# A change to a kernel

A Trainium2 kernel in raw Bass. Each change is traced through the code before it is run; then its result is given, and at the end why.

## The inputs

From the reference program:

~~~python
kernel_name = 'mk_early_fusion_embed_d4_tok_img768_r4_b00562'
~~~

The reference program's inputs, by name, type and shape:

~~~text
x: float32 [16, 3, 84, 84]
x_txt: int32 [16, 77]
L0_tok_conv_w: float32 [192, 3, 16, 16]
L0_tok_conv_b: float32 [192]
L0_tok_pos_table: float32 [1024, 192]
L0_txt_token_embeddings: float32 [50257, 192]
L0_attn_position_embeds: float32 [511, 192]
L0_attn_Wq: float32 [4, 48, 192]
L0_attn_Wk: float32 [4, 48, 192]
L0_attn_bk: float32 [768]
L0_attn_Wv: float32 [4, 48, 48]
L0_attn_bv: float32 [192]
L0_attn_r_kernel: float32 [192, 12, 64]
L0_attn_r_w_bias: float32 [12, 64]
L0_attn_r_r_bias: float32 [12, 64]
L0_attn_Wo: float32 [192, 192]
L0_attn_bo: float32 [192]
L0_attn_gamma: float32 [192]
L0_attn_beta: float32 [192]
L0_ffn_slots: float32 [64, 192]
L0_ffn_scale: float32 [64]
L0_ffn_fc1_weight: float32 [64, 192, 768]
L0_ffn_fc1_bias: float32 [64, 768]
L0_ffn_fc2_weight: float32 [64, 768, 192]
L0_ffn_fc2_bias: float32 [64, 192]
L0_ffn_norm_weight: float32 [192]
L1_attn_ln1_g: float32 [192]
L1_attn_ln1_b: float32 [192]
L1_attn_in_proj_w: float32 [192, 768]
L1_attn_conv_w: float32 [384, 4]
L1_attn_conv_b: float32 [384]
L1_attn_out_proj_w: float32 [384, 192]
L1_attn_ln2_g: float32 [192]
L1_attn_ln2_b: float32 [192]
L1_attn_qkv_w: float32 [192, 576]
L1_attn_qkv_b: float32 [576]
L1_attn_attn_proj_w: float32 [192, 192]
L1_attn_attn_proj_b: float32 [192]
L1_attn_ln3_g: float32 [192]
L1_attn_ln3_b: float32 [192]
L1_attn_ffn1_w: float32 [192, 768]
L1_attn_ffn1_b: float32 [768]
L1_attn_ffn2_w: float32 [768, 192]
L1_attn_ffn2_b: float32 [192]
L1_ffn_router_w: float32 [8, 192]
L1_ffn_w1: float32 [8, 512, 192]
L1_ffn_w2: float32 [8, 192, 512]
L2_attn_w_q: float32 [192, 768]
L2_attn_w_k: float32 [192, 768]
L2_attn_w_v: float32 [192, 768]
L2_attn_w_o: float32 [768, 192]
L2_attn_b_o: float32 [192]
L2_ffn_in_weight: float32 [768, 192]
L2_ffn_in_bias: float32 [768]
L2_ffn_out_weight: float32 [768, 192]
L3_attn_W_qkv: float32 [192, 576]
L3_attn_b_qkv: float32 [576]
L3_ffn_router_w: float32 [8, 192]
L3_ffn_w1: float32 [8, 192, 768]
L3_ffn_b1: float32 [8, 768]
L3_ffn_w2: float32 [8, 768, 192]
L3_ffn_b2: float32 [8, 192]
~~~

## The kernel

This version passes the check below. Parts that the changes do not touch are left out, as marked.

~~~python
from contextlib import ExitStack, contextmanager
import numpy as np
import concourse.bass as bass
from concourse import mybir
F32 = mybir.dt.float32
I32 = mybir.dt.int32
ACT = mybir.ActivationFunctionType
ALU = mybir.AluOpType
AX = mybir.AxisListType
NB = 16
T = 102
NPATCH = 25
D = 192
KD = 96
GB = 4
NG = NB // GB
TG = GB * T
HEADS = 12
HPU = 3
UPB = HEADS // HPU
TU = HPU * T
FF = 768
FT = FF // 128
NSLOT = 64
NE = 8
# ... lines 26 to 29 left out
RING = 4
QUADS = 16
# ... lines 32 to 35 left out
ROUND = 1.5 * 2.0 ** 23
YTC = 3 * NSLOT // 2 * NB + 2 * NB
QRING = 3
TILE = 128
PICKS = 2 * NB
TILES = (2 * NB * T + NE * (TILE - 1)) // TILE
XRING, WRING, YRING, HRING = 7, 5, 4, 2
# ... lines 43 to 48 stand in the diff
W1_LOADS = 6 + 8 + 8
W2_LOADS = 8 + 6
ROW_PARTS = ((0, 96), (96, T))
STORED = NG * 2 * 2 * 16
SBANKS, TBANKS, OBANKS, XBANKS, FBANKS = (0, 1), (2, 3), (4, 5), (6, 7), (2, 3, 6, 7)
class Count:
    def __init__(self, who, notes):
        self.who, self.notes = who, notes
        self.total, self.turn, self.per = {}, {}, {}
# ... lines 58 to 60 left out
    def now(self, name):
        n = self.total.get(name, 0) + self.turn.get(name, 0)
        per = self.per.get(name, 0)
        return n + self.i * per if self.i is not None and per else n
    def one(self, name, by=1):
        self.turn[name] = self.turn.get(name, 0) + by
        return by
    def take(self, name, by=1):
        self.one(name, by)
        return self.now(name)
    def bank(self, banks):
        n = self.turns_of_banks.get(banks, 0)
        self.turns_of_banks[banks] = n + 1
        return banks[n % len(banks)]
    def first_banks(self):
        self.turns_of_banks = {}
# ... lines 77 to 79 left out
        self.turn, self.per, self.turns_of_banks = {}, {}, {}
        self.i = None
    @contextmanager
    def loop(self, engine, times):
        self._settle(1)
        key = (self.who, self.loops)
        self.loops += 1
        self.per = dict(self.notes.get(key, {}))
        with engine.Fori(0, times) as i:
            self.i = i
            yield i
            self.notes[key] = dict(self.turn)
        self._settle(times)
def build(nc, t, out, scratch, flat, notes):
# ... lines 94 to 96 left out
    with ctx:
        def sb(name, shape, dt=F32):
            return ctx.enter_context(nc.sbuf_tensor(name, shape, dt))
        sem = {}
# ... lines 101 to 103 left out
        KZ = sb("KZ", [128, 2, 6, TG])
        KT, HT = KZ[:, 0, :, :], KZ[:, 1, :, :]
        KALL = KZ[:].rearrange("p a k t -> p (a k) t")
# ... lines 107 to 111 left out
        XN = sb("XN", [T, GB, D])
        X1 = sb("X1", [T, GB, D])
        XT = sb("XT", [KD, 2, TG])
        QT = sb("QT", [128, 6, TG])
# ... lines 116 to 129 left out
        second = sb("DW1", [T, GB * NSLOT])
# ... lines 131 to 150 left out
        def load_first(engine, q):
            j, s = q % QRING, RING * q
            rows = t["fc1"][s:s + RING].rearrange("s p k f -> (p k) s f")
            engine.dma_start(FULL[j], rows[0:128]).then_inc(sem[f"fc1_loaded{j}"], 16)
# ... lines 155 to 174 left out
        HG = [flat_ht[:, j * FF:(j + 1) * FF] for j in range(HRING)]
        ONEHOT = flat_kt[0:T, 0:PICKS * TILE // 2].rearrange("p (j s) -> p j s", j=PICKS)
        NAMED = AREA[0:T, 0:PICKS * HALVES].rearrange("p (j n) -> p j n", j=PICKS)
        XS = [V[:].rearrange("p (b d) -> p b d", b=NB), SLOTS[0:T, 0:NB * D].rearrange("p (b d) -> p b d", b=NB)]
# ... lines 179 to 200 left out
        MXU, SMU, RCU = (sb(name, [T, 4, GB]) for name in ("MXU", "SMU", "RCU"))
# ... lines 202 to 264 left out
        g1 = a1(KD, 3, 2)
        b1 = a1(KD, 3, 2)
        wqkv1, wqk1 = a1(KD, 2, 3 * D), a1(KD, 2, 2 * 384)
        bqk1, bv1 = a1(128, 6), a1(T, D)
        wp1, bp1 = a1(128, 3, D), a1(T, D)
# ... lines 270 to 273 left out
        wq2, wk2, wv2 = a2(KD, 2, FF), a2(KD, 2, FF), a2(KD, 2, FF)
        wo2, bo2 = a2(128, 6, D), a2(T, D)
# ... lines 276 to 319 left out
        UNITS = GB * UPB
        STEPS = UNITS + 7
        PROJBANK = OBANKS[1]
        SCORES, VALUES = (SBANKS + XBANKS[:1], SBANKS), (OBANKS[:1] + XBANKS[1:], OBANKS[:1])
# ... lines 324 to 339 left out
        def _(sp):
            at = Count("sp", notes)
            def load(dst, src, name):
                sp.dma_start(dst, src).then_inc(sem[name], at.one(name, 16))
            sp.sem_inc(sem["pr_stored"], at.one("pr_stored", 64))
# ... lines 345 to 352 left out
            for g in range(4):
                rows = slice((g % 2) * 48, (g % 2) * 48 + 48)
# ... lines 355 to 366 left out
            with at.loop(sp, NG) as g:
                for bb in range(GB):
                    here = scratch[bass.ds(g * GB + bb, 1)].rearrange("o t n -> (o t) n")
                    sp.wait_ge(sem["pr_ready"], at.take("pr_ready"))
                    for r0, r1 in ROW_PARTS:
                        sp.dma_start(here[r0:r1], PR[bb % 2][r0:r1].rearrange("p h n -> p (h n)")
                                     ).then_inc(sem["pr_stored"], at.one("pr_stored", 16))
# ... lines 374 to 422 left out
            def load_experts(w1, n):
                sp.wait_ge(sem["experts_known"], at.take("experts_known"))
                for i in range(TILES):
# ... lines 426 to 429 left out
                    rows = w1[bass.ds(e, 1)].rearrange("o p k f -> (o p k) f")
                    all_rows, half_rows = first_weights(r, n)
                    sp.dma_start(all_rows, rows[0:128, 0:n]).then_inc(sem[f"expert_in{r}"], 16)
# ... lines 433 to 438 left out
            def load_outputs():
                for r in range(YRING):
                    sp.wait_ge(sem[f"scattered{r}"], at.take(f"scattered{r}", 16 * len(range(r, TILES, YRING))))
# ... lines 442 to 463 left out
            with at.loop(sp, NG) as g:
                sp.wait_ge(sem["out_ready"], at.take("out_ready"))
                for p0, p1 in ROW_PARTS:
                    sp.dma_start(out[p0:p1, bass.ds(g * GB, GB), :], H[p0:p1, bass.ds(g * GB, GB), :]
                                 ).then_inc(sem["out_stored"], at.one("out_stored", 16))
            sp.wait_ge(sem["out_stored"], 2 * 16 * NG)
        @block.gpsimd
        def _(pool):
            at = Count("pool", notes)
            def step(ins):
                ins.then_inc(sem["pool_step"], at.one("pool_step"))
# ... lines 475 to 495 left out
            def power(half, rows=T, width=GB):
                pool.wait_ge(sem["power_in"], at.take("power_in"))
                pool.tensor_tensor(RS[0:rows, 0:width], VE[0:rows, 0:width], expo[0:rows, half, 0:width],
                                   ALU.pow).then_inc(sem["power_out"], at.one("power_out"))
# ... lines 500 to 503 left out
            def probabilities(powers_behind=()):
                for n in range(UNITS):
# ... lines 506 to 509 left out
                    scale = RCU[:, n % 4, 0:HPU].unsqueeze(2).to_broadcast([T, HPU, T])
                    pool.tensor_tensor(p, p, scale, ALU.mult).then_inc(sem["probs_ready"], 1)
            def dispatch(g):
                for p, n, rows, name in ((CW[g % 2], g % 2, T, "combine_in"), (DP[g % 2], 2 + g % 2, NSLOT, "dispatch_in")):
                    pool.wait_ge(sem["sums_ready"], at.take("sums_ready"))
                    scale = RCU[0:rows, n, 0:GB].unsqueeze(2).to_broadcast([rows, GB, p.shape[2]])
                    pool.tensor_tensor(p, p, scale, ALU.mult).then_inc(sem[name], 1)
            powers(1)
            pool.wait_ge(sem["power_out"], at.now("power_out"))
            for half in range(2):
                pool.memset(KZ[64 - 64 * half:128 - 64 * half, half, :, :], 0.0
                            ).then_inc(sem["halves_cleared"], at.one("halves_cleared"))
# ... lines 522 to 559 left out
            pool.memset(bqk1, 0.0).then_inc(sem["area_cleared"], 1)
# ... lines 561 to 563 left out
            for k in range(2):
                for q in range(2):
                    dst = wqk1[:, k, q * 384:(q + 1) * 384].rearrange("p (j u d) -> p u j d", j=HPU, d=32)
# ... lines 567 to 569 left out
            def gate(place):
                for c in range(CT3):
                    pool.wait_ge(sem["gate_ready"], at.take("gate_ready"))
                    pool.tensor_tensor(QT[:, CT3 * place + c, :], HT[:, c, :], HT[:, 3 + c, :], ALU.mult
                                       ).then_inc(sem["gated"], at.one("gated"))
# ... lines 575 to 585 left out
            pool.memset(KZ[:], 0.0).then_inc(sem["halves_cleared"], at.one("halves_cleared"))
# ... lines 587 to 622 left out
            for r in range(YRING):
                pool.wait_ge(sem[f"scattered{r}"], 16 * len(range(r, TILES, YRING)))
            for half in range(2):
                pool.memset(KZ[64 - 64 * half:128 - 64 * half, half, :, :], 0.0
                            ).then_inc(sem["halves_cleared"], at.one("halves_cleared"))
# ... lines 628 to 634 left out
        def _(dve):
            at = Count("dve", notes)
            tt, ts, stt = dve.tensor_tensor, dve.tensor_scalar, dve.scalar_tensor_tensor
            def step(ins):
                ins.then_inc(sem["vector_step"], at.one("vector_step"))
                dve.wait_ge(sem["vector_step"], at.now("vector_step"))
            def give(ins, name):
                ins.then_inc(sem[name], at.one(name))
            def full(k):
                dve.wait_ge(sem[f"bank_full{k}"], at.take(f"bank_full{k}"))
                return psum[k]
# ... lines 646 to 648 left out
            def free(ins, k):
                ins.then_inc(sem[f"bank_free{k}"], at.one(f"bank_free{k}"))
                dve.wait_ge(sem[f"bank_free{k}"], at.now(f"bank_free{k}"))
# ... lines 652 to 654 left out
            def passed(banks, n=1):
                for _ in range(n):
                    k = at.bank(banks)
                    at.one(f"bank_full{k}")
                    at.one(f"bank_free{k}")
# ... lines 660 to 717 left out
            def inverse_sums(n):
                dve.wait_ge(sem["exp_ready"], at.take("exp_ready"))
                give(dve.reciprocal(RCU[:, n % 4, 0:HPU], SMU[:, n % 4, 0:HPU]), "sums_ready")
                dve.wait_ge(sem["sums_ready"], at.now("sums_ready"))
            def attention(dv, pos, finish, between=None):
                for s in range(STEPS + 1):
                    n = s - 6
                    if 0 <= n < UNITS and av_filled(dv, n % UPB):
                        tile, k = 3 * av_place(dv, HPU * (n % UPB))[3], VALUES[pos][fill_of(dv, n) % len(VALUES[pos])]
                        dve.wait_ge(sem["values_ready"], at.take("values_ready"))
                        src = psum[k][:, 0:3 * T].rearrange("p (k t) -> p k t", k=3)
                        give(dve.tensor_copy(OT[n // UPB % 2][:, tile:tile + 3, :], src), "values_taken")
                        dve.wait_ge(sem["values_taken"], at.now("values_taken"))
                    if s < UNITS:
                        minima(s, pos)
                    if 0 <= s - 1 < UNITS:
                        inverse_sums(s - 1)
                    for bb in range(GB):
                        if s - 1 == proj_step(bb, 2):
                            finish(bb, full(PROJBANK)[0:T, 0:D], PROJBANK)
                    if between:
                        between(s)
            def values(v, dv, bias):
                per = 2 * D // dv
                v5 = by_head(dv)
                for first in range(0, GB * HEADS, per):
                    k = at.bank(OBANKS)
                    src = full(k)[0:T, 0:per * dv].rearrange("p (h d) -> p h d", d=dv)
                    if bias is None:
                        last = dve.tensor_copy(v5[:, first:first + per, 0:dv], src)
                    else:
                        for j in range(per // HEADS):
                            last = tt(v5[:, first + j * HEADS:first + (j + 1) * HEADS, 0:dv],
                                      src[:, j * HEADS:(j + 1) * HEADS, :],
                                      bias.rearrange("p (h d) -> p h d", d=dv), ALU.add)
                    free(last, k)
            def pairs(consume):
                for first in range(0, GB, 2):
                    k = at.bank(OBANKS)
                    o = full(k)
                    last = None
                    for bb in (first, first + 1):
                        last = consume(bb, o[0:T, (bb - first) * D:(bb - first + 1) * D])
                    free(last, k)
            for k in SBANKS + OBANKS:
                dve.sem_inc(sem[f"bank_free{k}"], at.one(f"bank_free{k}"))
            dve.sem_inc(sem["pos_used"], at.one("pos_used"))
# ... lines 765 to 789 left out
            def turn_d(g, first=False):
                dve.wait_ge(sem["power_out"], at.take("power_out"))
                if first:
                    dve.wait_ge(sem["xn_taken"], at.now("xn_ready"))
# ... lines 794 to 799 left out
                dve.wait_ge(sem["xn_ready"], at.now("xn_ready"))
            def lengths_d(g):
                x = XND[g]
                for bb in range(GB):
                    last = dve.tensor_tensor_reduce(out=X1[:, bb, :], in0=x[:, bb, :], in1=x[:, bb, :],
                                                    scale=1.0, scalar=0.0, op0=ALU.mult, op1=ALU.add,
# ... lines 806 to 822 left out
            def turn_a0(g):
                dve.wait_ge(sem["power_out"], at.take("power_out"))
                dve.wait_ge(sem["xn_taken"], at.now("xn_ready"))
# ... lines 826 to 828 left out
                dve.wait_ge(sem["xn_ready"], at.now("xn_ready"))
# ... lines 830 to 916 left out
            def slot_sums(g):
                for n, rows in ((g % 2, T), (2 + g % 2, NSLOT)):
                    dve.wait_ge(sem["exp_ready"], at.take("exp_ready"))
# ... lines 920 to 960 left out
            give(ts(bqk1[:, 0:3], bqk1[:, 0:3], -0.25, None, ALU.mult), "scaled")
            def prepare_c1(g):
                layernorm(h_of(g), a_of(g))
                power(ts(VE[:], MV[:, :, 1], 1.0 + EPS, EPS * EPS, ALU.mult, ALU.add))
                dve.wait_ge(sem["xn_taken"], at.now("xn_ready"))
                for bb in range(GB):
                    last = ts(xn(bb), h_of(g)(bb), MV[:, bb, 0:1], RS[:, bb:bb + 1], ALU.subtract, ALU.mult)
                give(last, "xn_ready")
                dve.wait_ge(sem["xn_ready"], at.now("xn_ready"))
            def convolve(g):
                for c in range(CT3):
                    dve.wait_ge(sem["gated"], at.take("gated"))
                    k = at.bank(SBANKS)
                    src = full(k)[:, 0:TG].rearrange("p (b t) -> p b t", b=GB)
# ... lines 975 to 978 left out
                                 y[:, :, lag:], ALU.mult, ALU.add))
                    give(stt(y[:, :, 3:], src[:, :, :T - 3], cw1[:, c, 0:1], y[:, :, 3:],
                             ALU.mult, ALU.add), "conv_ready")
                    mark(f"bank_free{k}")
            def convolved(g):
                pairs(lambda bb, o: tt(a_of(g)(bb), a_of(g)(bb), o, ALU.add))
            def prepare_a1(g):
# ... lines 986 to 991 stand in the diff
                layernorm(a_of(g), xn, name="xn_ready")
                step(tt(group(XA, g), group(XA, g), spread(bf2), ALU.add))
            def mlp_1(g):
                pairs(lambda bb, o: tt(a_of(g)(bb), a_of(g)(bb), o, ALU.add))
                step(tt(group(H, g), group(H, g), group(XA, g), ALU.add))
            def prepare_h(g):
                layernorm(h_of(g), xn, name="xn_ready")
            def prepare_rows(layer):
                def prepare(g):
                    layernorm(lambda bb: h_of(g)(bb).rearrange("p (k q) -> p k q", k=2),
                              lambda bb: XS[layer][:, g * GB + bb, :].rearrange("p (q k) -> p k q", k=2),
                              name="xn_ready", stats=h_of(g))
# ... lines 1004 to 1008 left out
            with at.loop(dve, NG - 2) as i:
# ... lines 1010 to 1023 left out
            def probabilities():
# ... lines 1025 to 1028 left out
                dve.wait_ge(sem["exp_ready"], at.take("exp_ready"))
# ... lines 1030 to 1054 left out
            def places(between=None):
# ... lines 1056 to 1096 left out
                dve.wait_ge(sem[f"bank_free{k}"], at.now(f"bank_free{k}"))
# ... lines 1098 to 1148 left out
            experts()
            def outputs_loaded(g, layer):
                dve.wait_ge(sem[f"y_loaded{g}"], (layer + 1) * 4 * 16)
            outputs_loaded(0, 0)
            dve.wait_ge(sem["w2_loaded"], 16 * W2_LOADS)
            def prepare_a2(g):
                add_outputs(g)
# ... lines 1156 to 1161 stand in the diff
                pairs(lambda bb, o: tt(h_of(g)(bb), h_of(g)(bb), o, ALU.add))
            def attend_3(g):
                for first in range(0, GB, 2):
                    k = at.bank(OBANKS)
                    o = full(k)
                    for bb in (first, first + 1):
                        last = tt(V[:, bb * D:(bb + 1) * D], o[0:T, (bb - first) * D:(bb - first + 1) * D],
                                  bv3, ALU.add)
                    free(last, k)
                k = at.bank(SBANKS)
                o = full(k)[0:T, 0:TG].rearrange("p (b t) -> p b t", b=GB)
# ... lines 1173 to 1193 left out
        def _(act):
            at = Count("act", notes)
            activation = act.activation
            def give(ins, name):
                ins.then_inc(sem[name], at.one(name))
            def full(k):
                act.wait_ge(sem[f"bank_full{k}"], at.take(f"bank_full{k}"))
                return psum[k]
            def free(ins, k):
                give(ins, f"bank_free{k}")
            def passed(k):
                at.one(f"bank_full{k}")
                at.one(f"bank_free{k}")
# ... lines 1207 to 1215 stand in the diff
                    else:
                        free(activation(dst[:, part, :], src, ACT.Identity, scale=scale[:, part:part + 1],
                                        bias=bias[:, part:part + 1]), k)
            def hidden(tiles, func, bias, src_ready=None):
                for m in range(tiles):
                    k = at.bank(FBANKS)
                    src = full(k)[:, 0:TG]
                    free(activation(HT[:, m, :], src, func, bias=0.0 if bias is None else bias(m)), k)
            def expert_hidden(n, func, bias=None):
                give(activation(amarked[:, 0:1], ident[0:1, 0:1], func), "gelu_loaded")
                act.wait_ge(sem["gelu_loaded"], at.now("gelu_loaded"))
                if bias is not None:
                    act.wait_ge(sem["experts_known"], at.now("experts_known") + 2)
                for i in range(TILES):
                    if bias is not None:
                        e = act.value_load(EXPERTS[0:1, i:i + 1], min_val=0, max_val=NE - 1)
                    for j in range(2):
                        k = at.bank(FBANKS)
                        src = full(k)
                        dst = HG[i % HRING][:, j * (n // 2):(j + 1) * (n // 2)]
                        if bias is None:
                            free(activation(dst, src[:, 0:n // 2], func), k)
                            continue
                        for m in range(n // 2 // 128):
                            c = slice(m * 128, (m + 1) * 128)
                            last = activation(dst[:, c], src[:, c], func,
                                              bias=bias(e, j * (n // 2 // 128) + m))
                        free(last, k)
# ... lines 1244 to 1251 stand in the diff
                        free(activation(PT[s % 2][:, 0:HPU, :], src, ACT.Copy), k)
                    if s < UNITS:
                        k = SCORES[bool(pos)][s % len(SCORES[bool(pos)])]
                        act.wait_ge(sem["probs_in"], at.take("probs_in"))
                        for j in range(HPU):
                            p = PB[s % 4][:, j, :]
                            last = activation(p, p if pos else psum[k][0:T, cols(j)], ACT.Exp, scale=-1.0,
                                              bias=MXU[:, s % 4, j:j + 1], accum_out=SMU[:, s % 4, j:j + 1])
# ... lines 1260 to 1265 stand in the diff
            k = at.bank(XBANKS)
            src = full(k)[0:KD, 0:2 * NSLOT].rearrange("p (k s) -> p k s", k=2)
            free(activation(slT[:], src, ACT.Copy), k)
            act.wait_ge(sem["w0_loaded"], W0_LOADS)
            act.wait_ge(sem["scaled"], 2)
            for p in range(6):
                k = at.bank(TBANKS)
                free(activation(RT[:, p, :], full(k)[:, 0:NREL], ACT.Copy), k)
            with at.loop(act, NG) as g:
                turned(XT)
                def queries(p):
                    k = at.bank(FBANKS)
                    if p in VECTOR_TILES:
                        return passed(k)
                    src = full(k)[:, 0:TG]
                    activation(QT[:, p, :], src, ACT.Identity, scale=-0.125, bias=rw0[:, p:p + 1])
                    free(activation(QR[:, p, :], src, ACT.Identity, scale=-0.125, bias=rr0[:, p:p + 1]), k)
                def keys(p):
                    k = at.bank(FBANKS)
                    if p in VECTOR_TILES:
                        return passed(k)
                    src = full(k)[:, 0:TG]
                    activation(KZ[0:64, 0, p, :], src[0:64], ACT.Identity, bias=bk0[0:64, p:p + 1])
                    free(activation(KZ[64:128, 1, p, :], src[64:128], ACT.Identity, bias=bk0[64:128, p:p + 1]), k)
                def pos_rows(bb, first=0, n=len(POS_PAIRS), banks=XBANKS):
                    if first == 0:
# ... lines 1292 to 1316 left out
            for g in range(NG):
# ... lines 1318 to 1328 left out
                k = at.bank(XBANKS)
# ... lines 1330 to 1332 left out
                activation(YTS[0][:, :, g * GB:(g + 1) * GB], src[0], ACT.Copy)
                free(activation(YTS[1][:, :, g * GB:(g + 1) * GB], src[1], ACT.Copy), k)
            at.first_banks()
            for q in range(QUADS):
# ... lines 1337 to 1339 left out
                ahead = q + QRING - 1
                if QRING <= ahead < QUADS:
                    act.wait_ge(sem[f"fc2_used{ahead % QRING}"], ahead // QRING)
                    load_second(act, ahead)
            for b in range(NB):
                k = at.bank(XBANKS)
                free(activation(Y2[b % 2], full(k)[0:NSLOT, 0:D], ACT.Copy), k)
            act.wait_ge(sem["w1_loaded"], 16 * W1_LOADS)
            act.wait_ge(sem["padded"], 1)
            act.wait_ge(sem["scaled"], 3)
            with at.loop(act, NG) as g:
                turned(XT, g1[:, 0, :], b1[:, 0, :])
                for c in range(CT3):
                    act.wait_ge(sem["gated"], at.take("gated"))
                    k = at.bank(TBANKS)
# ... lines 1355 to 1375 stand in the diff
            def router_inputs():
                for g in range(NG):
                    turned(XT)
            act.wait_ge(sem["attn1_done"], 1)
            router_inputs()
# ... lines 1381 to 1397 stand in the diff
            with at.loop(act, NG) as g:
                turned(XT)
                for dst in range(4):
                    k = at.bank(XBANKS)
                    free(activation((QT, KT)[dst // 2][0:KD, dst % 2, :], full(k)[0:KD, 0:TG], ACT.Identity,
                                    bias=bqk3[:, dst:dst + 1]), k)
            router_inputs()
            exponentials(E1[0], name="exp_ready")
            expert_hidden(FF, ACT.Gelu, lambda e, m: bb1[:, bass.ds(e, 1), m])
        @block.tensor
        def _(pe):
            at = Count("pe", notes)
            def claim(banks, k=None):
                k = at.bank(banks) if k is None else k
                pe.wait_ge(sem[f"bank_free{k}"], at.now(f"bank_full{k}") + 1)
                return k, psum[k]
            def filled(ins, k):
                ins.then_inc(sem[f"bank_full{k}"], at.one(f"bank_full{k}"))
                return k, at.now(f"bank_full{k}")
            def moved(*fillings):
                for k, n in fillings:
                    pe.wait_ge(sem[f"bank_free{k}"], n + 1)
            def product(dst, pieces):
                for n, (lhsT, rhs) in enumerate(pieces):
                    last = pe.matmul(dst, lhsT, rhs, start=n == 0, stop=n == len(pieces) - 1)
                    if n == 0 and len(pieces) > 1:
                        say_taken(last)
                return last
            fresh = []
            def say_taken(ins):
# ... lines 1428 to 1437 stand in the diff
                return out
            def halves(src, bb, part):
                return src[:, bb, part * KD:(part + 1) * KD]
            def in_twos(src, bb, part):
                return src[:, bb, :].rearrange("p (q k) -> p k q", k=2)[:, part, :]
            def xt(x=XN, part_of=halves):
                pe.wait_ge(sem["xn_ready"], at.take("xn_ready"))
                moved(*turn_group(x, part_of))
                fresh.append(True)
            def two(w, n0, n1, x=XT):
                return [(w[:, part, n0:n1], x[:, part, :]) for part in range(2)]
            def token_rows(x, bb, w, n0=0, n1=D):
                return [(x[:, part, cols(bb)], w[:, part, n0:n1]) for part in range(w.shape[1])]
            def pairs(pieces):
                out = []
                for first in range(0, GB, 2):
                    k, p = claim(OBANKS)
                    for bb in (first, first + 1):
                        last = product(p[0:T, (bb - first) * D:(bb - first + 1) * D], pieces(bb))
                    out.append(filled(last, k))
                return out
            def mlp(tiles, w1, x, w2):
                tokens = []
                for m in range(tiles):
                    k, p = claim(FBANKS)
                    last = product(p[:, 0:TG], [(w1[:, part, m * 128:(m + 1) * 128], x(part)) for part in range(2)])
                    tokens.append(filled(last, k))
                for first in range(0, GB, 2):
                    k, p = claim(OBANKS)
                    for bb in (first, first + 1):
                        for m in range(tiles):
                            if bb == 0:
                                moved(tokens[m])
# ... lines 1471 to 1477 stand in the diff
                parts = 3 if dv == 16 else 6
                def taken(f):
                    pe.wait_ge(sem["values_taken"], before + f + 1)
                for s in range(STEPS):
                    if s < UNITS:
                        bb, unit = s // UPB, s % UPB
                        k = banks[s % len(banks)]
                        if s < len(banks):
                            pe.wait_ge(sem[f"bank_free{k}"], at.now(f"bank_full{k}") + 1)
                        else:
                            pe.wait_ge(sem["exp_ready"], at.take("exp_ready"))
                        for j in range(HPU):
                            tile = unit // per_tile * HPU + j
                            last = pe.matmul(psum[k][0:T, cols(j)], QT[:, tile, cols(bb)],
                                             KALL[:, unit % per_tile * (HEADS // per_tile) + tile, cols(bb)],
                                             start=True, stop=True)
                        last.then_inc(sem["scores_ready"], at.one("scores_ready"))
                    for bb in range(GB):
                        for i in range(3):
                            if s != proj_step(bb, i):
                                continue
                            if i == 0:
                                taken(fills(dv) * (bb + 1) - 1)
                                k, p = claim(None, PROJBANK)
                            for m in range(i * parts // 3, (i + 1) * parts // 3):
                                last = pe.matmul(psum[PROJBANK][0:T, 0:D], OT[bb % 2][:, m, :], wo[:, m, :],
                                                 start=m == 0, stop=m == parts - 1)
                            if i == 2:
                                filled(last, PROJBANK)
                    n = s - 5
                    if 0 <= n < UNITS:
                        bb, unit = n // UPB, n % UPB
                        f = fill_of(dv, n)
                        k = places[f % len(places)]
                        if n == 0:
                            moved(*v_moved)
                        moved(pt_moved[n])
                        if f >= len(places) and (unit == 0 or av_filled(dv, unit - 1)):
                            taken(f - len(places))
                        for j in range(HPU):
                            h = HPU * unit + j
                            row, rows, tile, _ = av_place(dv, h)
                            last = pe.matmul(psum[k][row:row + rows, cols(tile)],
                                             by_head(dv)[:, bb * HEADS + h, :], PT[n % 2][:, j, :],
                                             start=True, stop=True)
                        if av_filled(dv, unit):
                            last.then_inc(sem["values_ready"], 1)
                    n = s - 3
                    if 0 <= n < UNITS:
                        pe.wait_ge(sem["probs_ready"], at.take("probs_ready"))
                        k, p = claim(TBANKS)
                        for j in range(HPU):
                            last = pe.transpose(p[0:T, cols(j)], PB[n % 4][:, j, :], ident[0:T, 0:T])
# ... lines 1531 to 1536 stand in the diff
            for g in range(NG):
                k, p = claim(OBANKS)
                for n in range(KP // 128):
                    for j in range(GB):
                        last = pe.matmul(p[32 * j:32 * j + NPATCH, 0:D], patchT[:, n, g * GB + j, :], convT[:, n, :],
                                         start=n == 0, stop=n == KP // 128 - 1)
                f = filled(last, k)
            moved(f)
            pe.wait_ge(sem["constants_ready"], 1)
            pe.wait_ge(sem["xn_ready"], at.take("xn_ready"))
            k, p = claim(XBANKS)
# ... lines 1548 to 1550 left out
            filled(last, k)
            fresh.append(True)
            pe.wait_ge(sem["w0_loaded"], W0_LOADS)
            r_moved = []
            for p6 in range(6):
                k, p = claim(TBANKS)
                r_moved.append(filled(product(p[:, 0:NREL], [(rker[:, part, p6 * 128:(p6 + 1) * 128],
                                                              posT[:, part, :]) for part in range(2)]), k))
            moved(*r_moved[-2:])
            pe.wait_ge(sem["halves_cleared"], at.take("halves_cleared", 2))
            with at.loop(pe, NG) as g:
# ... lines 1562 to 1567 left out
                def pos(bb, first=0, n=len(POS_PAIRS), banks=XBANKS):
# ... lines 1569 to 1586 left out
                v_moved = []
# ... lines 1588 to 1606 left out
            for g in range(NG):
# ... lines 1608 to 1610 left out
                pe.wait_ge(sem[f"bank_free{k}"], at.now(f"bank_full{k}") + 1)
                for bb in range(GB):
                    last = pe.transpose(psum[k][0:NSLOT, cols(bb)], LG4[g % 2][:, bb, :], ident[0:T, 0:T])
                last.then_inc(sem["scores_ready"], at.one("scores_ready"))
# ... lines 1615 to 1640 left out
            pe.wait_ge(sem[f"bank_free{last_bank}"], at.now(f"bank_full{last_bank}") + 1)
            def into_slots(q):
                j = q % QRING
                pe.wait_ge(sem[f"fc1_loaded{j}"], 48 * (q // QRING + 1))
                for c0, c1 in ((0, 512), (512, FF)):
# ... lines 1646 to 1651 left out
                    for r in range(RING):
                        s, rows = RING * q + r, slice(64 * (r % 2), 64 * (r % 2) + 64)
# ... lines 1654 to 1703 left out
            pe.wait_ge(sem[f"bank_free{y_moved[0]}"], at.now(f"bank_full{y_moved[0]}") + 1)
            y2 = {}
            for s in range(NB + 1):
# ... lines 1707 to 1712 left out
                if s >= 1:
# ... lines 1714 to 1720 left out
                    if b % 2:
                        filled(last, kk)
# ... lines 1723 to 1726 left out
            def convolution_in():
                at.first_banks()
                xt()
                for c in range(CT3):
                    k, p = claim(SBANKS)
                    filled(product(p[:, 0:TG], two(win1, c * 128, (c + 1) * 128)), k)
                    k, p = claim(TBANKS)
                    filled(product(p[:, 0:TG], two(win1, INNER + c * 128, INNER + (c + 1) * 128)), k)
            def convolution_out(place):
                pe.wait_ge(sem["gated"], at.take("gated", CT3) + CT3)
                pairs(lambda bb: token_rows(QT[:, CT3 * place:CT3 * place + CT3, :], bb, wout1))
            convolution_in()
            with at.loop(pe, (NG - 2) // 2):
                for place in range(2):
                    convolution_in()
                    convolution_out(place)
            convolution_in()
# ... lines 1744 to 1758 stand in the diff
            def stay_busy(n):
                for _ in range(n):
                    pe.matmul(psum[SBANKS[0]][:, 0:128], ident[:], ident[:], start=True, stop=True)
            def router_inputs(w, layer):
                for g in range(NG):
                    pe.wait_ge(sem["xn_ready"], at.take("xn_ready"))
                    turned = turn_group(XS[layer][:, g * GB:(g + 1) * GB, :], in_twos)
                    stay_busy(3)
                    moved(*turned)
                    fresh.append(True)
                    k, p = claim(OBANKS)
                    for bb in range(GB):
                        last = product(p[0:T, bb * NE:(bb + 1) * NE], token_rows(XT, bb, w, 0, NE))
                    filled(last, k)
                    stay_busy(5)
            def ranks():
                stay_busy(18)
                pe.wait_ge(sem["mask_ready"], at.take("mask_ready"))
                k, p = claim(OBANKS)
                pe.matmul(p[0:T, 0:NE], ones[0:T, 0:T], COUNT, start=True, stop=True)
                filled(pe.matmul(p[0:T, NE:2 * NE], BEFORE, COUNT, start=True, stop=True), k)
                stay_busy(24)
            def tables():
                k, p = claim(OBANKS)
# ... lines 1783 to 1795 left out
            def experts(n, layer):
# ... lines 1797 to 1803 left out
                def turn(i):
                    r = i % XRING
                    pe.wait_ge(sem[f"gathered{r}"], at.take(f"gathered{r}", 16))
                    k, p = claim(SBANKS)
                    say_used(pe.transpose(p[:, 0:TILE], XG[r][:, 0:TILE], ident[:]))
                    turns[i] = filled(pe.transpose(p[:, TILE:2 * TILE], XG[r][:, TILE:2 * TILE], ident[:]), k)
                def first(i):
# ... lines 1811 to 1814 left out
                    banks = [claim(FBANKS) for _ in range(2)]
# ... lines 1816 to 1827 left out
                def second(i):
                    e = pe.value_load(EXPERTS[0:1, i:i + 1], min_val=0, max_val=NE - 1)
                    moved(*hidden[i])
                    k, p = claim(OBANKS)
# ... lines 1832 to 1835 left out
                    filled(last, k)
                turn(0)
                for i in range(TILES + 1):
                    if i < TILES:
                        first(i)
                    if i + 1 < TILES:
                        turn(i + 1)
                    if i >= 1:
                        second(i - 1)
            router_inputs(rt1, 0)
            at.one("exp_ready")
            pe.wait_ge(sem["router_ready"], at.take("router_ready"))
            k, p = claim(OBANKS)
            filled(pe.matmul(p[0:T, 0:NB * NE], ones[0:T, 0:T], E1[0].rearrange("p b e -> p (b e)"),
                             start=True, stop=True), k)
            ranks()
            tables()
# ... lines 1853 to 1872 stand in the diff
            with at.loop(pe, NG) as g:
                xt()
                qk = []
                for dst in range(4):
                    k, p = claim(XBANKS)
                    qk.append(filled(product(p[0:KD, 0:TG], two(wqkv3, dst * KD, (dst + 1) * KD)), k))
                v_moved = pairs(lambda bb: token_rows(XT, bb, wqkv3, 2 * D, 3 * D))
                moved(*qk[-2:])
                k, p = claim(SBANKS)
                for bb in range(GB):
                    last = product(p[0:T, cols(bb)], [(KT[0:KD, part, cols(bb)], QT[0:KD, part, cols(bb)])
                                                      for part in range(2)])
                moved(*v_moved, filled(last, k))
                pairs(lambda bb: [(PT[0][:, bb, :], V[:, bb * D:(bb + 1) * D])])
# ... lines 1887 to 1890 left out
def laid_out(i):
    a = {k: np.asarray(v) for k, v in i.items()}
    rows = lambda v, n=T: np.ascontiguousarray(np.broadcast_to(v, (n,) + v.shape))
# ... lines 1894 to 1965 left out
~~~

## The check

Each version is built for the chip and then run in the instruction-level simulator with its race detector on. The run must end, and the outputs must be finite and agree with the reference within bounds. A version can fail by a data race, a semaphore race, a deadlock, NaN or inf, wrong values, a read of memory that it has not written, or a refusal by the build. The simulator fills memory that was never written with NaN and refuses most reads of bytes that still belong to an earlier tile.

## Change 1, to the kernel above

~~~diff
--- before.py
+++ after.py
@@ -43,6 +43,8 @@
 HALVES = 2 * TILES
 POS_PAIRS = ((0, 1), (3, 4), (2, 6), (5, 9), (7, 8), (10, 11))
 POS_STEPS = (0, 1, 2, 3, 4, 5)
+DRAIN, DRAIN_TILES = 16, {3: {17: (0, 1), 18: (2,), 19: (3,), 20: (4,), 21: (5,)},
+                          6: {17: (0, 1), 18: (2, 3), 19: (4, 5), 20: (6, 7), 21: (8, 9), 22: (10, 11)}}
 VECTOR_TILES = (1, 4)
 MARKS = tuple(range(8))
 W0_LOADS = 16 * (12 + 3 + 7)
@@ -986,6 +988,7 @@
                 layernorm(a_of(g), xn, name="xn_ready")
                 step(tt(group(XA, g), group(XA, g), spread(bp1), ALU.add))
             def attend_1(g):
+                passed(SBANKS, 8)
                 values(V, 16, bv1)
                 attention(16, False, lambda bb, o, k: free(tt(a_of(g)(bb), a_of(g)(bb), o, ALU.add), k))
             def prepare_f1(g):
@@ -1156,6 +1159,7 @@
                 layernorm(h_of(g), xn, name="xn_ready")
                 step(tt(group(H, g), group(H, g), spread(bo2), ALU.add))
             def attend_2(g):
+                passed(SBANKS, 14)
                 values(V, 64, None)
                 attention(64, False, lambda bb, o, k: free(tt(h_of(g)(bb), h_of(g)(bb), o, ALU.add), k))
             def mlp_2(g):
@@ -1207,9 +1211,9 @@
             def mark(name):
                 n = at.bank(MARKS)
                 give(activation(amarked[:, n:n + 1], ident[0:1, 0:1], ACT.Copy), name)
-            def turned(dst, scale=None, bias=None):
+            def turned(dst, scale=None, bias=None, banks=XBANKS):
                 for part in range(2):
-                    k = at.bank(XBANKS)
+                    k = at.bank(banks)
                     src = full(k)[0:KD, 0:TG]
                     if scale is None:
                         free(activation(dst[:, part, :], src, ACT.Copy), k)
@@ -1244,8 +1248,8 @@
             def exponentials(buf, scale=1.0, name="probs_ready"):
                 act.wait_ge(sem["probs_in"], at.take("probs_in"))
                 give(activation(buf, buf, ACT.Exp, scale=scale), name)
-            def attention(pos=None):
-                for s in range(UNITS + 4):
+            def attention(pos=None, beside=None):
+                for s in range(UNITS + (7 if beside else 4)):
                     if 0 <= s - 4 < UNITS:
                         k = at.bank(TBANKS)
                         src = full(k)[0:T, 0:TU].rearrange("p (h t) -> p h t", h=HPU)
@@ -1260,6 +1264,8 @@
                         give(last, "exp_ready")
                     if pos and s in POS_STEPS:
                         pos(2 + POS_STEPS.index(s) // 3, 2 * (POS_STEPS.index(s) % 3), 2)
+                    if beside:
+                        beside(s)
             for k in TBANKS + XBANKS:
                 act.sem_inc(sem[f"bank_free{k}"], 1)
             act.wait_ge(sem["constants_ready"], 1)
@@ -1355,21 +1361,29 @@
                     free(activation(HT[:, 3 + c, :], full(k)[:, 0:TG], ACT.Silu), k)
                     act.wait_ge(sem["conv_ready"], at.take("conv_ready"))
                     give(activation(HT[:, c, :], HT[:, c, :], ACT.Silu), "gate_ready")
-            with at.loop(act, NG) as g:
-                turned(XT, g1[:, 1, :], b1[:, 1, :])
-                for dst in range(3):
-                    k = at.bank(XBANKS)
-                    free(activation(QT[:, dst, :], full(k)[:, 0:TG], ACT.Identity, scale=-0.25,
-                                    bias=bqk1[:, dst:dst + 1]), k)
-                for j in range(3):
-                    k = at.bank(XBANKS)
-                    src = full(k)[:, 0:TG]
-                    for u in range(UPB):
-                        rows = slice(32 * u, 32 * u + 32)
-                        last = activation(KALL[rows, 3 * u + j, :], src[rows], ACT.Identity,
-                                          bias=bqk1[rows, 3 + j:4 + j])
-                    free(last, k)
+            def in_drain(turn, n, tile):
+                def beside(s):
+                    if s == DRAIN:
+                        turn()
+                    for j in DRAIN_TILES[n].get(s, ()):
+                        tile(j)
+                at.first_banks()
+                turn()
+                for j in range(2 * n):
+                    tile(j)
+                with at.loop(act, NG - 1):
+                    attention(beside=beside)
                 attention()
+            def tile_1(j):
+                k = at.bank(SBANKS)
+                src = full(k)[:, 0:TG]
+                if j < 3:
+                    return free(activation(QT[:, j, :], src, ACT.Identity, scale=-0.25, bias=bqk1[:, j:j + 1]), k)
+                for u in range(UPB):
+                    rows = slice(32 * u, 32 * u + 32)
+                    last = activation(KALL[rows, 3 * u + j - 3, :], src[rows], ACT.Identity, bias=bqk1[rows, j:j + 1])
+                free(last, k)
+            in_drain(lambda: turned(XT, g1[:, 1, :], b1[:, 1, :], SBANKS), 3, tile_1)
             with at.loop(act, NG) as g:
                 turned(XT, g1[:, 2, :], b1[:, 2, :])
                 hidden(FT, ACT.Gelu, lambda m: bf1[:, m:m + 1])
@@ -1381,17 +1395,14 @@
             exponentials(E1[0], name="exp_ready")
             expert_hidden(I1, ACT.Silu)
             act.wait_ge(sem["w2_loaded"], 16 * W2_LOADS)
-            with at.loop(act, NG) as g:
-                turned(XT)
-                for p in range(6):
-                    k = at.bank(XBANKS)
-                    free(activation(QT[:, p, :], full(k)[:, 0:TG], ACT.Copy, scale=-0.125), k)
-                for p in range(6):
-                    k = at.bank(XBANKS)
-                    src = full(k)[:, 0:TG]
-                    activation(KZ[0:64, 0, p, :], src[0:64], ACT.Copy)
-                    free(activation(KZ[64:128, 1, p, :], src[64:128], ACT.Copy), k)
-                attention()
+            def tile_2(j):
+                k = at.bank(SBANKS)
+                src = full(k)[:, 0:TG]
+                if j < 6:
+                    return free(activation(QT[:, j, :], src, ACT.Copy, scale=-0.125), k)
+                activation(KZ[0:64, 0, j - 6, :], src[0:64], ACT.Copy)
+                free(activation(KZ[64:128, 1, j - 6, :], src[64:128], ACT.Copy), k)
+            in_drain(lambda: turned(XT, banks=SBANKS), 6, tile_2)
             with at.loop(act, NG) as g:
                 turned(XT)
                 hidden(FT, ACT.Gelu, lambda m: bi2[:, m:m + 1])
@@ -1428,10 +1439,10 @@
                 if fresh:
                     fresh.clear()
                     ins.then_inc(sem["xn_taken"], 1)
-            def turn_group(src, part_of):
+            def turn_group(src, part_of, banks=XBANKS):
                 out = []
                 for part in range(2):
-                    k, p = claim(XBANKS)
+                    k, p = claim(banks)
                     for bb in range(GB):
                         last = pe.transpose(p[0:KD, cols(bb)], part_of(src, bb, part), ident[0:T, 0:T])
                     out.append(filled(last, k))
@@ -1471,7 +1482,7 @@
                             last = pe.matmul(p[0:T, (bb - first) * D:(bb - first + 1) * D], HT[:, m, cols(bb)],
                                              w2[:, m, 0:D], start=m == 0, stop=m == tiles - 1)
                     filled(last, k)
-            def attention(per_tile, dv, wo, v_moved, pos=None):
+            def attention(per_tile, dv, wo, v_moved, pos=None, beside=None):
                 pt_moved = {}
                 banks, places = SCORES[bool(pos)], VALUES[bool(pos)]
                 before = at.now("values_taken")
@@ -1531,6 +1542,8 @@
                         pt_moved[n] = filled(last, k)
                     if pos and s in POS_STEPS:
                         pos(2 + POS_STEPS.index(s) // 3, 2 * (POS_STEPS.index(s) % 3), 2)
+                    if beside:
+                        beside(s)
                 at.one("values_taken", fills(dv) * GB)
                 at.one("exp_ready", len(banks))
             pe.wait_ge(sem["patches_loaded"], 64)
@@ -1744,15 +1757,40 @@
             convolution_out(0)
             convolution_out(1)
             zeros_there(1)
-            with at.loop(pe, NG) as g:
-                xt()
-                qk = []
-                for dst in range(6):
-                    k, p = claim(XBANKS)
-                    qk.append(filled(product(p[:, 0:TG], two(wqk1, dst * 128, (dst + 1) * 128)), k))
-                v_moved = pairs(lambda bb: token_rows(XT, bb, wqkv1, 2 * D, 3 * D))
-                moved(*qk[-2:])
-                attention(4, 16, wp1, v_moved)
+            def in_drain(n, weights, values, per_tile, dv, wo):
+                def tile(j):
+                    k, p = claim(SBANKS)
+                    filled(product(p[:, 0:TG], weights(j)), k)
+                def turn():
+                    pe.wait_ge(sem["xn_ready"], at.take("xn_ready"))
+                    turned = turn_group(XN, halves, SBANKS)
+                    fresh.append(True)
+                    return turned
+                def ahead():
+                    turned = []
+                    def beside(s):
+                        if s == DRAIN:
+                            pe.wait_ge(sem["exp_ready"], at.now("exp_ready") + len(SCORES[0]))
+                            turned.extend(turn())
+                        for j in DRAIN_TILES[n].get(s, ()):
+                            if j == 0:
+                                moved(*turned)
+                            tile(j)
+                    return beside
+                def front():
+                    v_moved = values()
+                    for k in SBANKS:
+                        pe.wait_ge(sem[f"bank_free{k}"], at.now(f"bank_full{k}") + 1)
+                    return v_moved[-2:]
+                at.first_banks()
+                moved(*turn())
+                for j in range(2 * n):
+                    tile(j)
+                with at.loop(pe, NG - 1):
+                    attention(per_tile, dv, wo, front(), beside=ahead())
+                attention(per_tile, dv, wo, front())
+            in_drain(3, lambda j: two(wqk1, j * 128, (j + 1) * 128),
+                     lambda: pairs(lambda bb: token_rows(XT, bb, wqkv1, 2 * D, 3 * D)), 4, 16, wp1)
             with at.loop(pe, NG) as g:
                 xt()
                 mlp(FT, wf1, lambda part: XT[:, part, :], wf2)
@@ -1853,20 +1891,14 @@
             experts(I1, 0)
             pe.wait_ge(sem["w2_loaded"], 16 * W2_LOADS)
             pe.wait_ge(sem["halves_cleared"], at.take("halves_cleared", 2))
-            with at.loop(pe, NG) as g:
-                xt()
-                qk = []
-                for w in (wq2, wk2):
-                    for p6 in range(6):
-                        k, p = claim(XBANKS)
-                        qk.append(filled(product(p[:, 0:TG], two(w, p6 * 128, (p6 + 1) * 128)), k))
+            def values_2():
                 v_moved = []
                 for bb in range(GB):
                     for c in range(0, FF, 2 * D):
                         k, p = claim(OBANKS)
                         v_moved.append(filled(product(p[0:T, 0:2 * D], token_rows(XT, bb, wv2, c, c + 2 * D)), k))
-                moved(*qk[-2:])
-                attention(2, 64, wo2, v_moved[-2:])
+                return v_moved
+            in_drain(6, lambda j: two((wq2, wk2)[j // 6], j % 6 * 128, (j % 6 + 1) * 128), values_2, 2, 64, wo2)
             with at.loop(pe, NG) as g:
                 xt()
                 mlp(FT, wi2, lambda part: XT[:, part, :], wu2)
~~~

### Trace

1. The hunks, in order.
 - Constants: `DRAIN = 16`, and `DRAIN_TILES` mapping steps 17..21 or 17..22 to tiles.
 - DVE `attend_1` and `attend_2`: `passed(SBANKS, 8)` and `passed(SBANKS, 14)`, touching the counts of `bank_full`/`bank_free` 0 and 1.
 - ACT `turned`: a `banks` argument.
 - ACT `attention`: a `beside` callback and 23 steps in place of 20.
 - ACT layer 1 and layer 2 loops: `in_drain`, `tile_1` and `tile_2`. PSUM reads move from XBANKS (6, 7) to SBANKS (0, 1); writes go to XT, QT, KALL/KZ.
 - PE `turn_group`: a `banks` argument. PE `attention`: `beside`.
 - PE layer 1 and layer 2 loops: `in_drain` with `tile`, `turn`, `ahead` and `front`, claiming SBANKS and waiting on `exp_ready`, `xn_ready` and `bank_free`.

2. Tile lists. For n = 3, steps 17..21 hold 0,1 / 2 / 3 / 4 / 5: six tiles, equal to `range(2 * n)`. For n = 6, steps 17..22 hold twelve. `STEPS = UNITS + 7 = 23`, so PE reaches s = 22, and ACT's `UNITS + 7` also reaches 22. The schedules match in length and order.

3. Does the drain overwrite live scores? `SCORES[False]` is (0, 1, 6). In PE `attention`, s = 0..2 wait on `bank_free`, and s = 3..15 take `exp_ready`, 13 takes. At s = 16 the callback waits for `at.now("exp_ready") + len(SCORES[0])`, which is 13 + 3 = 16, so every Exp of the unit list has finished. DVE's minima precede each Exp through `probs_in`. The closing `at.one("exp_ready", len(banks))` adds the same 3 afterwards. Banks 0 and 1 are free of scores at that point, and QT and KALL are no longer read for group g.

4. XT and XN. The values of group g read XT in `front()`. The next write of XT by ACT waits for transposes that PE issues at s = 16. The Trainium skill's TensorE page says that matmuls start and complete in program order, so the earlier XT reads are over. `fresh.append(True)` at s = 16 is consumed by the first two-piece `product`, tile 0 at s = 17, which sends `xn_taken`. The matmuls between do not go through `product`. Where DVE prepares group g+1 relative to attending g is left out; that order stays open.

5. Cycle at the drain? PE s = 17 needs `pt_moved[12]`, which ACT gives at its s = 16 before its callback. Tile 0 needs ACT's two turned copies, also of ACT's s = 16. Nothing printed on ACT there waits for a later PE step, so no cycle is seen.

6. DVE counts. PE fills SBANKS 2 + 6 = 8 times per group in layer 1, four per bank, and 2 + 12 = 14 in layer 2, seven per bank. `passed(SBANKS, 8)` and `passed(SBANKS, 14)` add 4 + 4 and 7 + 7. The counts of DVE are kept right.

7. ACT counts of the same semaphores. `Count("act", notes)` keeps its own `total` and `turn`. ACT's `full(k)` is `act.wait_ge(sem[f"bank_full{k}"], at.take(f"bank_full{k}"))`, an absolute value. ACT therefore has to count the fills that another engine consumes, which is what its helper `passed(k)` and the `VECTOR_TILES` branches are for.
 Before layer 1, PE `convolution_in` does `claim(SBANKS)` and `filled(...)` for c = 0, 1, 2 after `first_banks()`, so banks 0, 1, 0. `convolution_in` runs once, then (4 − 2)/2 · 2 = 2 times in the loop, then once: 4 times. `bank_full0` rises by 8 and `bank_full1` by 4. The consumer is DVE: `k = at.bank(SBANKS)`, `full(k)` in `convolve`.
 Does ACT count these? Its convolution loop is printed in full: `turned(XT, g1[:, 0, :], b1[:, 0, :])`, the `gated` wait, `k = at.bank(TBANKS)`, the Silu into `HT[:, 3 + c, :]`, `conv_ready`, the second Silu. No line there counts bank 0 or 1, and none is added by the diff. Some earlier ACT lines are left out, but they belong to earlier phases; ACT's printed startup increments only TBANKS + XBANKS.

8. First trips of ACT `in_drain(..., 3, tile_1)`. Let F be the SBANKS fills before the convolution, and assume ACT counted all of them. `turned` waits `bank_full0 >= F0 + 1`, then `bank_full1 >= F1 + 1`. Real values after the last `convolution_in` are F0 + 8 and F1 + 4, so both pass on old fills. PE's `turn()` fill would be F0 + 9 and F1 + 5. `tile_1(0)`..`tile_1(5)` then wait bank 0 for F0 + 2, 3, 4 and bank 1 for F1 + 2, 3, 4: all met already. ACT gets through the whole prologue without waiting for any transpose or product of layer 1. If ACT had counted fewer than F, the waits are weaker still.

9. What collides. After its last `gate_ready` ACT runs ahead and `tile_1(0..2)` writes `QT[:, j, :]` for j = 0..2. Meanwhile `convolution_out(0)` on PE, which reads `token_rows(QT[:, CT3 * place:CT3 * place + CT3, :], ...)` with place 0, is issued after the last `convolution_in()` and may still be reading those tiles. Pool's `gate(1)` writes only QT 3..5, and nothing in ACT's stream waits for PE's read. The reads of `psum[0]` and `psum[1]` are likewise unordered against the layer 1 transposes that PE writes there.

10. Is there a reverse edge that orders them? PE's `claim` waits `bank_free0 >= at.now("bank_full0") + 1`. DVE's own `mark(f"bank_free{k}")` of the last convolution slice already meets that value, so it does not order PE's transpose behind ACT's read. ACT's early frees also add to `bank_free0` beside DVE's mark, so a semaphore complaint is possible as a second form. Values would be wrong too, since ACT would copy convolution products as XT. An endless wait does not follow: waits become easier, not harder.

11. Layer 2 has the same gap: PE's expert `turn(i)` claims SBANKS, and ACT's `expert_hidden` counts only FBANKS. DVE's `passed` lines do not touch ACT's object.

12. Operands. ACT reading PSUM with fp32 into SBUF is legal, and `[:, 0:TG]` is 408 fp32, 1632 bytes, inside one 2 KiB bank. No new buffer is allocated.

13. Weighing: the drain schedule closes, but ACT enters banks 0 and 1 without the eight and four earlier fills that DVE consumed. Its `bank_full` waits are stale on every schedule. Unordered accesses to QT and to PSUM banks 0 and 1 come first; the mixed `bank_free` increments rank second, wrong values third. The forecast is a data race at the start of layer 1.

Verdict before the run: it fails with a data race (chance of passing: 7 in 100).

### Result

The version failed with a data race.

~~~text
RaceCondition: Single-core race (core 0)
WRITE(QT) without proper synchronization with prior op READ(QT) which is PE instruction #2151, but this WRITE is only synchronized with PE instructions through #2150.
Prior Instruction I-13446 :  PE Matmult wait:S[bank_free4]>=31 out=[dt.float32@bank4_set:[[512, 102], [1, 192]]] in=[dt.float32@AREA_set+4800:[[13620, 128], [1, 192]], dt.float32@QT_set:[[2448, 128], [1, 102]]] start_tensor_calc=True stop_tensor_calc=False tile_size=(128, 128) tile_position=(0, 0) 
Current Instruction I-8581 : ACT Activation wait:S[bank_full0]>=2 out=[dt.float32@QT_set:[[2448, 128], [1, 408]]] in=[dt.float32@bank0_set:[[512, 128], [1, 408]], dt.float32@AREA_set+8091:[[13620, 128], [1, 1]], -0.25, 0] func=ActivationFunctionType.Identity  update:S[bank_free0]++1
~~~

## Trying a fix

Steps 7 to 9 found it. `bank_full0>=2` is ACT's wait for tile 0: ACT counted no earlier fill. Old fills release its QT write (I-8581) against PE's read (I-13446, #2151), ordered only through #2150. Step 11's layer 2 gap needs PE's totals too.

~~~diff
--- before.py
+++ after.py
@@ -1368,4 +1368,8 @@
                     for j in DRAIN_TILES[n].get(s, ()):
                         tile(j)
+                before = notes.get(("drain", n), {})
+                for k in SBANKS:
+                    seen = at.now(f"bank_full{k}")
+                    at.one(f"bank_full{k}", before.get(k, seen) - seen)
                 at.first_banks()
                 turn()
@@ -1784,4 +1788,5 @@
                     return v_moved[-2:]
                 at.first_banks()
+                notes[("drain", n)] = {k: at.now(f"bank_full{k}") for k in SBANKS}
                 moved(*turn())
                 for j in range(2 * n):
~~~

PE records its exact totals of banks 0 and 1 before each prologue, and ACT starts from them, so every drain wait names its own fill in both layers. ACT is traced before PE, so this needs a second build with the same `notes`; `loop` reads its counts ahead in the same way, which makes one likely. The other risk is the left-out order in which DVE prepares group g+1: attending g first would deadlock at step 16. Chance of passing: 76 in 100.

The patched version passed the check.

The run confirms that the fault is gone; the patched version was not run on a chip. The patch cures it in both layers: ACT's waits now name the fills of its own tiles. It adds no instruction and keeps the drain schedule of the change. Layer 2's count was not tested alone. That a second build shares `notes` was a guess at left-out lines, and the pass supports it: an empty record would leave the old counts. No deadlock came at step 16.

## Why change 1 failed

The deciding rule is in the code: `full(k)` waits for an absolute value from the engine's own counter, so an engine that starts to read a bank has to count the fills that another engine consumed there.

Before the change ACT read the products of layer 1 from XBANKS, which it did count. Its QT write therefore waited for those products, which PE issues behind the reads of `convolution_out`.

A chip would be harmed: the Trainium skill's overview says that engines are ordered only by semaphores, and ACT would copy old PSUM data.

The trace in hindsight. Steps 7 to 9 decided it, including the QT read of `convolution_out(0)`. Step 4 is false for the failing version where it says "The next write of XT by ACT waits for transposes that PE issues at s = 16". After four fills per bank in the prologue, ACT's first drain wait on bank 0 asks for 5, and the four `convolution_in` calls alone had filled that bank 8 times. Step 8 rested on a guess, "assume ACT counted all of them"; ACT had counted none, which its hedge covered. Step 11's layer 2 gap is real in the code, and the patched version closes it. Step 9's PSUM collision and step 10's wrong values were not seen in a run.

To carry over. When a consumer engine moves to a PSUM bank whose earlier fills another engine consumed, check that its own absolute wait count includes those fills, not only the new ones.
